# A change to a kernel

A Trainium2 kernel in Tile for eight cores. Each change is traced through the code before it is run; then its result is given, and at the end why.

## The inputs

From the reference program:

~~~python
kernel_name = 'mk_xattn_ffn_d1_seqx_r2_09bacb'
~~~

The reference program's inputs, by name, type and shape, before any split over the cores:

~~~text
x: bfloat16 [2, 2048, 512]
ctx_1024: bfloat16 [2, 128, 512]
L0_xattn_Wq: bfloat16 [512, 512]
L0_xattn_bq: bfloat16 [512]
L0_xattn_Wk: bfloat16 [512, 512]
L0_xattn_bk: bfloat16 [512]
L0_xattn_Wv: bfloat16 [512, 512]
L0_xattn_bv: bfloat16 [512]
L0_xattn_Wo: bfloat16 [512, 512]
L0_xattn_bo: bfloat16 [512]
L0_ffn_router_w: bfloat16 [16, 512]
L0_ffn_correction_bias: bfloat16 [16]
L0_ffn_gate_w: bfloat16 [16, 512, 128]
L0_ffn_up_w: bfloat16 [16, 512, 128]
L0_ffn_down_w: bfloat16 [16, 128, 512]
L0_ffn_shared_gate_w: bfloat16 [1024, 512]
L0_ffn_shared_up_w: bfloat16 [1024, 512]
L0_ffn_shared_down_w: bfloat16 [512, 1024]
~~~

## The kernel

This version passes the check below.

~~~python
import numpy as np
import ml_dtypes
import concourse.bass as bass
from concourse import mybir
from concourse.libnrt import PhysicalAddress
from concourse.replica_groups import get_dma_mask_from_physical, logical_to_physical_core_id
F32 = mybir.dt.float32
BF = mybir.dt.bfloat16
ALU = mybir.AluOpType
ACTF = mybir.ActivationFunctionType
AX = mybir.AxisListType
L = 2048
SCALE = 0.25 / 512.0
EPS = 1e-5
def input_shard_spec():
    return {
        "x": ("core_a", ("core_b", "hbm"), None),
        "ctx_1024": ("core_a", None, None),
    }
def _constants():
    n = np.arange(L)
    h = np.zeros(L)
    odd = n % 2 == 1
    h[odd] = (2.0 / L) / np.tan(np.pi * n[odd] / L)
    q = np.arange(128)
    idx = (128 * np.arange(16)[None, :, None] + q[None, None, :] - q[:, None, None]) % L
    t = -h[idx].astype(np.float32)
    hi = t.astype(ml_dtypes.bfloat16)
    lo = (t - hi.astype(np.float32)).astype(ml_dtypes.bfloat16)
    hilb = np.stack([hi, lo], 1).reshape(128, 2 * 2048)
    sel = np.zeros((2, 80, 3, 48))
    for r in range(8):
        b, qq = divmod(r, 4)
        for m in range(2):
            for c in range(5):
                g = (4 * qq - 1 + m + c) % 16
                for v, i in enumerate((g, 15 - g, (16 - g) % 16)):
                    sel[b, 10 * r + 5 * m + c, v, i] += 1
                    sel[b, 10 * r + 5 * m + c, v, [16 + i, 32 + i]] += 1 - 2 * m
    sel = sel.reshape(2 * 80, 144).astype(np.float32)
    pick = np.zeros((4, 16, 5))
    for qq in range(4):
        for a in range(5):
            pick[qq, (4 * qq - 1 + a) % 16, a] = 1
    pick = pick.reshape(64, 5).astype(ml_dtypes.bfloat16)
    return hilb, sel, pick
def kernel(tc, ins, outs):
    nc = tc.nc
    out = outs[0]
    groups = [list(range(8))]
    hilb_np, sel_np, pick_np = _constants()
    hilb_d = nc.inline_tensor(hilb_np, name="c_hilb")
    sel_d = nc.inline_tensor(sel_np, name="c_sel")
    pick_d = nc.inline_tensor(pick_np, name="c_pick")
    gsk = nc.dram_tensor("gsk", [128 * 770], F32)
    combd = nc.dram_tensor("combd", [16, 512], BF)
    pid_sp = nc.sync.partition_id()
    V, A, P, G, SP = nc.vector, nc.scalar, nc.tensor, nc.gpsimd, nc.sync
    from contextlib import ExitStack
    with ExitStack() as es:
        es.enter_context(tc.manual_schedule())
        wp = es.enter_context(tc.sbuf_pool(name="wp", bufs=1))
        ps = es.enter_context(tc.psum_pool(name="ps", bufs=1))
        natcm = tc.sbuf_pool(name="nat", bufs=1)
        nat = natcm.__enter__()
        EARLY = {"sg_n", "su_n", "sd_n", "hilb", "sk", "wk_t", "wq_t", "wv_t", "wqT", "gsb", "wo_t", "x_t", "xT",
                 "rsb", "nmb", "ahi", "alo", "khi", "klo", "k32", "ctxT", "ctx_t", "prodb", "prod", "lnb", "vocT2", "bo_b", "xcT", "s32", "v32", "vT"}
        def T(shape, dt, name, **kw):
            return (nat if name in EARLY else wp).tile(shape, dt, name=name, **kw)
        def PS(name, dt=F32, cols=512, tag="t"):
            return ps.tile([128, cols], dt, name=name, tag=tag, bufs=4)
        anti = T([128, 128], BF, "anti")
        ident = T([128, 128], BF, "ident")
        ident32 = T([128, 128], F32, "ident32")
        onehot = T([128, 10, 10], F32, "onehot")
        blk = T([16, 16, 16], F32, "blk")
        inv512b = T([128, 128], BF, "inv512b")
        ones32 = T([128, 16], F32, "ones32")
        inv512 = T([128, 1], F32, "inv512")
        epsc = T([128, 1], F32, "epsc")
        warm = T([128, 512], BF, "warm", tag="wv")
        V.memset(warm[:], 0.0)
        V.memset(epsc[:], EPS)
        V.memset(inv512b[:], 1.0 / 512)
        V.memset(inv512[:], 1.0 / 512)
        V.memset(ones32[:], 1.0)
        def pat(t, pattern, base, mult):
            G.memset(t, 0.0)
            G.affine_select(out=t, in_=t, compare_op=ALU.not_equal, fill=1.0, base=base, pattern=pattern,
                            channel_multiplier=mult)
        pat(anti[:], [[1, 128]], -127, 1)
        pat(ident[:], [[-1, 128]], 0, 1)
        pat(ident32[:], [[-1, 128]], 0, 1)
        pat(blk[:], [[-1, 16], [0, 16]], 0, 1)
        G.memset(onehot[:], 0.0)
        for c in range(10):
            G.memset(onehot[:, c, c:c + 1], 1.0)
        gsb = T([128, 768], F32, "gsb")
        G.memset(gsb[:, 0:128], 0.0)
        G.memset(gsb[:, 640:768], 0.0)
        dT = T([10, 256], F32, "dT")
        G.memset(dT[:, 128:129], 0.0)
        A.preload_act_table_set("natural_log_exp_and_others")
        ctx_t = T([128, 512], BF, "ctx_t")
        SP.dma_start(out=ctx_t[:], in_=ins["ctx_1024"][0])
        wk_t = T([128, 4, 512], BF, "wk_t", tag="re")
        SP.dma_start(out=wk_t[:], in_=ins["L0_xattn_Wk"][:, :].rearrange("(p k) n -> p k n", p=128))
        wq_t = T([128, 4, 512], BF, "wq_t")
        SP.dma_start(out=wq_t[:], in_=ins["L0_xattn_Wq"][:, :].rearrange("(p k) n -> p k n", p=128))
        bkv = T([128, 2, 4], BF, "bkv")
        A.dma_start(out=bkv[:, 0, :], in_=ins["L0_xattn_bk"][:].rearrange("(p j) -> p j", j=4))
        x_t = T([128, 4, 512], BF, "x_t")
        SP.dma_start(out=x_t[:], in_=ins["x"][0].rearrange("(i p) c -> p i c", p=128))
        A.dma_start(out=bkv[:, 1, :], in_=ins["L0_xattn_bv"][:].rearrange("(p j) -> p j", j=4))
        bo_c = T([128, 4], BF, "bo_c")
        A.dma_start(out=bo_c[:], in_=ins["L0_xattn_bo"][:].rearrange("(p k) -> p k", k=4))
        rw_n = T([16, 512], BF, "rw_n")
        A.dma_start(out=rw_n[:], in_=ins["L0_ffn_router_w"][:, :])
        wv_t = T([128, 4, 512], BF, "wv_t")
        SP.dma_start(out=wv_t[:], in_=ins["L0_xattn_Wv"][:, :].rearrange("(p k) n -> p k n", p=128))
        bo_b = T([128, 512], BF, "bo_b")
        SP.dma_start(out=bo_b[:], in_=ins["L0_xattn_bo"][:].partition_broadcast(128))
        wo_t = T([128, 4, 512], BF, "wo_t")
        SP.dma_start(out=wo_t[:], in_=ins["L0_xattn_Wo"][:, :].rearrange("(p k) n -> p k n", p=128))
        hilb = T([128, 2, 16, 128], BF, "hilb")
        SP.dma_start(out=hilb[:], in_=hilb_d[:, :].rearrange("p (h d r) -> p h d r", h=2, d=16))
        sel = T([80, 3, 48], F32, "sel")
        SP.dma_start(out=sel[:].rearrange("r v c -> r (v c)"), in_=sel_d[bass.ds(pid_sp // 4 * 80, 80), :])
        pick = T([16, 5], BF, "pick")
        SP.dma_start(out=pick[:], in_=pick_d[bass.ds(pid_sp % 4 * 16, 16), :])
        cb_b = T([128, 16], BF, "cb_b")
        SP.dma_start(out=cb_b[:], in_=ins["L0_ffn_correction_bias"][:].partition_broadcast(128))
        sg_n = T([128, 8, 512], BF, "sg_n")
        su_n = T([128, 8, 512], BF, "su_n")
        sd_n = T([128, 4, 1024], BF, "sd_n")
        sg_v = ins["L0_ffn_shared_gate_w"][:, :].rearrange("(j q) c -> q j c", q=128)
        su_v = ins["L0_ffn_shared_up_w"][:, :].rearrange("(j q) c -> q j c", q=128)
        SP.dma_start(out=sg_n[:, 0:4], in_=sg_v[:, 0:4])
        def rsqrt(dst, var, name, n, scale=1.0):
            ln = T([128, n], F32, name, **({"tag": "rc"} if n == 512 else {}))
            A.activation(ln[:], var, ACTF.Ln, bias=epsc[:], scale=scale)
            A.activation(dst, ln[:], ACTF.Exp, scale=-0.5)
        def cols4(w, k, j):
            return w[:, k, :].rearrange("p (q j) -> p j q", j=4)[:, j, :]
        def csplit(w, k):
            return w.rearrange("t (p k) -> t k p", k=4)[:, k, :]
        pwarm = PS("p_warm", tag="acc")
        for i in range(5):
            P.matmul(pwarm[:], warm[:, 0:128], warm[:], start=True, stop=True)
        p1 = PS("p_ctx", BF, 1024)
        for k in range(4):
            P.transpose(p1[:, 128 * k:128 * k + 128], csplit(ctx_t[:], k), anti[:])
        ctxT = T([128, 4, 128], BF, "ctxT")
        V.tensor_copy(ctxT[:], p1[:, 0:512].rearrange("p (k s) -> p k s", k=4))
        for i in range(4):
            P.matmul(pwarm[:, 0:256], warm[:, 0:128], warm[:, 0:256], start=True, stop=True)
        bkv32 = T([128, 2, 4], F32, "bkv32")
        V.tensor_copy(bkv32[:, 0], bkv[:, 0])
        pk = PS("p_k")
        for j in range(4):
            for k in range(4):
                P.matmul(pk[:, 128 * j:128 * j + 128], cols4(wk_t, k, j), ctxT[:, k, :], start=k == 0, stop=k == 3)
        k32 = T([128, 4, 128], F32, "k32", tag="ra")
        V.tensor_tensor(k32[:], pk[:].rearrange("p (j s) -> p j s", j=4),
                        bkv32[:, 0, :].unsqueeze(2).to_broadcast([128, 4, 128]), ALU.add)
        khi = T([128, 4, 128], BF, "khi")
        A.copy(khi[:], k32[:])
        klo = T([128, 4, 128], BF, "klo")
        V.tensor_tensor(klo[:], k32[:], khi[:], ALU.subtract)
        wqT = T([128, 4, 4, 128], BF, "wqT")
        for h in range(2):
            pw = PS(f"p_wq{h}", BF, 1024)
            for jj in range(2):
                for k in range(4):
                    o = 128 * (4 * jj + k)
                    P.transpose(pw[:, o:o + 128], cols4(wq_t, k, 2 * h + jj), ident[:])
            (A.copy, V.tensor_copy)[h](wqT[:, 2 * h:2 * h + 2], pw[:].rearrange("p (j k c) -> p j k c", j=2, k=4))
        xT = T([128, 4, 512], BF, "xT")
        st1 = T([128, 4, 6], F32, "st1")
        mv1 = T([128, 4, 2], F32, "mv1")
        for i in range(2):
            V.bn_stats(st1[:, i, :], x_t[:, i, :])
        for h in range(2):
            px = PS(f"p_x{h}", BF, 1024, tag="acc")
            for kk in range(2):
                for i in range(4):
                    o = 512 * kk + 128 * i
                    P.transpose(px[:, o:o + 128], csplit(x_t[:, i, :], 2 * h + kk), ident[:])
            A.copy(xT[:, 2 * h:2 * h + 2, :], px[:].rearrange("p (k t) -> p k t", k=2))
        for i in range(2, 4):
            V.bn_stats(st1[:, i, :], x_t[:, i, :])
        for i in range(4):
            V.bn_aggr(mv1[:, i, :], st1[:, i, :])
        nmean = T([128, 4], BF, "nmean")
        V.tensor_scalar(nmean[:], mv1[:, :, 0], -1.0, None, ALU.mult)
        rs1 = T([128, 4], F32, "rs1")
        pa = PS("p_a")
        for k in range(4):
            for j in range(4):
                P.matmul(pa[:, 128 * k:128 * k + 128], wqT[:, j, k, :], khi[:, j, :], start=j == 0, stop=False)
                P.matmul(pa[:, 128 * k:128 * k + 128], wqT[:, j, k, :], klo[:, j, :], start=False, stop=j == 3)
        ahi = T([128, 4, 128], BF, "ahi")
        pav = pa[:].rearrange("p (k s) -> p k s", k=4)
        A.copy(ahi[:], pav)
        rsqrt(rs1[:], mv1[:, :, 1], "rs1l", 4)
        alo = T([128, 4, 128], BF, "alo")
        V.tensor_tensor(alo[:], pav, ahi[:], ALU.subtract)
        rs1h = T([128, 2, 4], BF, "rs1h")
        V.tensor_copy(rs1h[:, 0], rs1[:])
        V.tensor_tensor(rs1h[:, 1], rs1[:], rs1h[:, 0], ALU.subtract)
        asum32 = T([128, 128], F32, "asum32")
        V.tensor_reduce(asum32[:], pa[:].rearrange("p (k s) -> p s k", k=4), AX.X, ALU.add)
        asum = T([128, 128], BF, "asum")
        V.tensor_copy(asum[:], asum32[:])
        pgs = [PS(f"p_g{v}") for v in range(2)]
        halves = [slice(256 * v, 256 * v + 256) for v in range(2)]
        for v in range(2):
            for k in range(4):
                P.matmul(pgs[v][:, 0:256], ahi[:, k, :], xT[:, k, halves[v]], start=k == 0, stop=False)
        pmb = PS("p_mb", tag="acc")
        for i in range(4):
            P.matmul(pmb[:, 128 * i:128 * i + 128], nmean[:, i:i + 1].to_broadcast([128, 128]), ident[:], start=True, stop=True)
        nmb = T([128, 512], BF, "nmb")
        A.copy(nmb[:], pmb[:])
        prs = PS("p_rs", tag="acc")
        for i in range(4):
            for h in range(2):
                P.matmul(prs[:, 128 * i:128 * i + 128], rs1h[:, h, i:i + 1].to_broadcast([128, 128]), ident[:], start=h == 0, stop=h == 1)
        rsb = T([128, 512], F32, "rsb", tag="rc")
        A.copy(rsb[:], prs[:])
        gdst = gsk[0:128 * 768].rearrange("(s f) -> s f", f=768)
        for v in range(2):
            for k in range(4):
                P.matmul(pgs[v][:, 0:256], alo[:, k, :], xT[:, k, halves[v]], start=False, stop=False)
            P.matmul(pgs[v][:, 0:256], asum[:], nmb[:, halves[v]], start=False, stop=True)
            V.tensor_tensor(gsb[:, 128 + 256 * v:384 + 256 * v], pgs[v][:, 0:256], rsb[:, halves[v]], ALU.mult)
            SP.dma_start(out=gdst[:, 384 * v:384 * v + 384], in_=gsb[:, 384 * v:384 * v + 384])
        sk = T([128, 2, 640], F32, "sk")
        SP.dma_start(out=sk[:, 0, :], in_=bass.AP(gsk, 127, [[767, 128], [1, 640]]))
        SP.dma_start(out=sk[:, 1, :], in_=bass.AP(gsk, 1, [[769, 128], [1, 640]]))
        xb = T([128, 4, 512], F32, "xb")
        for i in range(4):
            G.tensor_tensor(xb[:, i, :], x_t[:, i, :], bo_b[:], ALU.add)
        xcT = T([128, 4, 512], BF, "xcT", tag="re")
        for k in range(4):
            G.tensor_tensor(xcT[:, k, :], xT[:, k, :], nmb[:], ALU.add)
        SP.dma_start(out=sg_n[:, 4:8], in_=sg_v[:, 4:8])
        SP.dma_start(out=su_n[:, 0:4], in_=su_v[:, 0:4])
        ga, ua, da = [], [], []
        def load_experts(q, upto):
            es_ = slice(4 * q, 4 * q + 4)
            if len(ga) <= q:
                ga.append(T([128, 4, 4, 128], BF, f"ga{q}"))
                SP.dma_start(out=ga[q][:], in_=ins["L0_ffn_gate_w"][es_].rearrange("e (p k) h -> p e k h", p=128))
                ua.append(T([128, 4, 4, 128], BF, f"ua{q}"))
                SP.dma_start(out=ua[q][:], in_=ins["L0_ffn_up_w"][es_].rearrange("e (p k) h -> p e k h", p=128))
            if upto == 3:
                da.append(T([128, 4, 512], BF, f"da{q}"))
                SP.dma_start(out=da[q][:], in_=ins["L0_ffn_down_w"][es_].rearrange("e h c -> h e c"))
        sgT = T([128, 8, 4, 128], BF, "sgT")
        suT = T([128, 8, 4, 128], BF, "suT")
        sdT = T([128, 8, 512], BF, "sdT")
        def shared_batch(n, ev):
            w, h = divmod(n, 4)
            pp = PS(f"p_s{n}", BF, 1024, tag="acc")
            for jj in range(2):
                for k in range(4):
                    o = 128 * (4 * jj + k)
                    j = 2 * h + jj
                    src = sd_n[:, k, 128 * j:128 * j + 128] if w == 2 else csplit((sg_n, su_n)[w][:, j, :], k)
                    P.transpose(pp[:, o:o + 128], src, ident[:])
            if w == 2:
                ev(sdT[:, 2 * h:2 * h + 2, :], pp[:].rearrange("p (j c) -> p j c", j=2))
            else:
                ev((sgT, suT)[w][:, 2 * h:2 * h + 2], pp[:].rearrange("p (j k c) -> p j k c", j=2, k=4))
        V.tensor_copy(bkv32[:, 1], bkv[:, 1])
        pv = PS("p_v", tag="acc")
        for j in range(4):
            for k in range(4):
                P.matmul(pv[:, 128 * j:128 * j + 128], cols4(wv_t, k, j), ctxT[:, k, :], start=k == 0, stop=k == 3)
        rwc = T([16, 512], F32, "rwc", tag="rd")
        rsum = T([16, 2], F32, "rsum")
        A.activation(rwc[:], rw_n[:], ACTF.Identity, accum_out=rsum[:, 0:1])
        A.mul(rsum[:, 1:2], rsum[:, 0:1], -1.0 / 512)
        A.activation(rwc[:], rw_n[:], ACTF.Identity, bias=rsum[:, 1:2])
        rwh = T([16, 2, 512], BF, "rwh")
        A.copy(rwh[:, 0], rwc[:])
        v32 = T([128, 4, 128], F32, "v32", tag="rb")
        V.tensor_tensor(v32[:], pv[:].rearrange("p (j s) -> p j s", j=4),
                        bkv32[:, 1, :].unsqueeze(2).to_broadcast([128, 4, 128]), ALU.add)
        vT = T([128, 2, 4, 128], BF, "vT")
        V.tensor_copy(vT[:, 0], v32[:])
        V.tensor_tensor(vT[:, 1], v32[:], vT[:, 0], ALU.subtract)
        V.tensor_tensor(rwh[:, 1], rwc[:], rwh[:, 0], ALU.subtract)
        shared_batch(0, A.copy)
        pvo = PS("p_vo", tag="acc")
        for h in range(2):
            for j in range(4):
                P.matmul(pvo[:], vT[:, h, j, :], wo_t[:, j, :], start=h == 0 and j == 0, stop=h == 1 and j == 3)
        prw = PS("p_rw", BF, 1024, tag="acc")
        for h in range(2):
            for k in range(4):
                P.transpose(prw[:, 64 * h + 16 * k:64 * h + 16 * k + 16], csplit(rwh[:, h, :], k), ident[0:16, 0:16])
        rwT = T([128, 2, 4, 16], BF, "rwT")
        A.copy(rwT[:].rearrange("p h k e -> p (h k e)"), prw[:, 0:128])
        vo = T([128, 512], BF, "vo", tag="wv")
        A.copy(vo[:], pvo[:])
        st2 = T([128, 4, 6], F32, "st2")
        mv2 = T([128, 4, 2], F32, "mv2")
        for i in range(4):
            V.bn_stats(st2[:, i, :], xb[:, i, :])
        vst = T([128, 6], F32, "vst")
        vmv = T([128, 2], F32, "vmv")
        V.bn_stats(vst[:], pvo[:])
        V.bn_aggr(vmv[:], vst[:])
        voc = T([128, 512], BF, "voc")
        vocl = T([128, 512], BF, "vocl")
        V.tensor_scalar(voc[:], pvo[:], vmv[:, 0:1], None, ALU.subtract)
        V.scalar_tensor_tensor(vocl[:], pvo[:], vmv[:, 0:1], voc[:], ALU.subtract, ALU.subtract)
        plog = PS("p_log")
        plv = plog[:, 0:64].rearrange("p (i e) -> p i e", i=4)
        for h in range(2):
            for k in range(4):
                P.matmul(plv, bo_c[:, k:k + 1].to_broadcast([128, 128]),
                         rwT[:, h, k, :].unsqueeze(1).to_broadcast([128, 4, 16]), start=h == 0 and k == 0, stop=False)
        for i in range(4):
            for h in range(2):
                for k in range(4):
                    P.matmul(plog[:, 16 * i:16 * i + 16], xT[:, k, 128 * i:128 * i + 128], rwT[:, h, k, :], start=False, stop=False)
        pd = PS("p_d")
        for c in range(10):
            o = 128 * (c % 5)
            P.matmul(pd[0:10, 0:128], onehot[:, c, :], sk[:, c // 5, o:o + 128], start=c == 0, stop=c == 9)
        V.tensor_copy(dT[:, 0:128], pd[0:10, 0:128])
        V.tensor_copy(dT[:, 129:256], pd[0:10, 127:0:-1])
        pvt = PS("p_vt", BF, 1024, tag="acc")
        for h in range(2):
            for k in range(4):
                P.transpose(pvt[:, 512 * h + 128 * k:512 * h + 128 * k + 128], csplit((voc, vocl)[h][:], k), ident[:])
        vocT2 = T([128, 2, 4, 128], BF, "vocT2")
        A.mul(vocT2[:, 0].rearrange("p k s -> p (k s)"), pvt[:, 0:512], 2.0)
        V.tensor_scalar(vocT2[:, 1].rearrange("p k s -> p (k s)"), pvt[:, 512:1024], 2.0, None, ALU.mult)
        pgq = PS("p_gq")
        hl = [(h, g, k) for (h, g) in ((0, 0), (0, 1), (1, 0)) for k in range(4)]
        for k in range(4):
            P.matmul(pgq[:], vocT2[:, 0, k, :], xT[:, k, :], start=k == 0, stop=False)
        def value_products():
            pq = PS("p_q", tag="acc")
            for k in range(4):
                P.matmul(pgq[:], vocT2[:, 1, k, :], xT[:, k, :], start=False, stop=False)
            for n, (h, g, k) in enumerate(hl):
                P.matmul(pq[:, 0:128], vocT2[:, h, k, :], vocT2[:, g, k, :], start=n == 0, stop=n == 11)
            for h in range(2):
                for k in range(4):
                    P.matmul(pq[:, 128:129], vocT2[:, h, k, :], bo_c[:, k:k + 1], start=h == 0 and k == 0, stop=h == 1 and k == 3)
            for n, (h, g, k) in enumerate(hl):
                P.matmul(pq[:, 144:160], vocT2[:, h, k, :], rwT[:, g, k, :], start=n == 0, stop=n == 11)
            return pq
        def value_tail(pq):
            qh = T([128, 2, 128], BF, "qh")
            V.tensor_scalar(qh[:, 0], pq[:, 0:128], 0.25, None, ALU.mult)
            V.scalar_tensor_tensor(qh[:, 1], pq[:, 0:128], 0.25, qh[:, 0], ALU.mult, ALU.subtract)
            vbo2 = T([128, 1], F32, "vbo2")
            V.tensor_copy(vbo2[:], pq[:, 128:129])
            vorw = T([128, 2, 16], BF, "vorw")
            V.tensor_scalar(vorw[:, 0], pq[:, 144:160], 0.5, None, ALU.mult)
            V.scalar_tensor_tensor(vorw[:, 1], pq[:, 144:160], 0.5, vorw[:, 0], ALU.mult, ALU.subtract)
            return qh, vbo2, vorw
        dall = T([80, 256], F32, "dall")
        with tc.collective(replica_groups=groups, shared_outs=[dall[:]], sems=1) as cc:
            (recv,) = cc.sems
            inc = cc.remote_dma_broadcast_einops(dall[:], dT[:], remote_sem=recv, repeat="R p c -> S (R p) c")
            cc.wait_inc(recv, inc, acquire=[dall[:]])
        for i in range(4):
            V.bn_aggr(mv2[:, i, :], st2[:, i, :])
        bst = T([128, 6], F32, "bst")
        bmv = T([128, 2], F32, "bmv")
        V.bn_stats(bst[:], bo_b[:])
        V.bn_aggr(bmv[:], bst[:])
        mv2h = T([128, 2, 4], BF, "mv2h")
        V.tensor_copy(mv2h[:, 0], mv2[:, :, 1])
        V.tensor_tensor(mv2h[:, 1], mv2[:, :, 1], mv2h[:, 0], ALU.subtract)
        boc = T([128, 4], F32, "boc")
        V.tensor_scalar(boc[:], bo_c[:], bmv[:, 0:1], None, ALU.subtract)
        gate = T([1, 4], F32, "gate")
        SP.dma_start(out=gate[:], in_=dall[0:1, 0:4])
        SP.dma_start(out=su_n[:, 4:8], in_=su_v[:, 4:8])
        SP.dma_start(out=sd_n[:], in_=ins["L0_ffn_shared_down_w"][:, :].rearrange("(m p) h -> p m h", p=128))
        load_experts(0, 2)
        shared_batch(1, A.copy)
        shared_batch(2, A.copy)
        zf = T([128, 2, 32], BF, "zf")
        pz, py = PS("p_z"), PS("p_y")
        for (t, c0, c1) in ((pz, 16, 48), (py, 0, 16)):
            for n, (v, lo, wd) in enumerate(((0, 0, 128), (2, 0, 1), (1, 128, 128))):
                P.matmul(t[0:wd, 0:c1 - c0], dall[:, lo:lo + wd], sel[:, v, c0:c1], start=n == 0, stop=n == 2 and t is pz)
        V.tensor_copy(zf[:, 0], pz[:, 0:32])
        V.tensor_tensor(zf[:, 1], pz[:, 0:32], zf[:, 0], ALU.subtract)
        for (hz, hh) in ((0, 0), (0, 1), (1, 0)):
            for d in range(16):
                P.matmul(py[:, 0:16], hilb[:, hh, d, :], zf[:, hz, 16 - d:32 - d], start=False, stop=hz == 1 and d == 15)
        corr = T([128, 16], F32, "corr")
        V.tensor_copy(corr[:], py[:, 0:16])
        pc = PS("p_c")
        pyv = pc[0:16, 0:128]
        P.transpose(pyv, corr[:], ident32[:])
        cT = T([16, 128], F32, "cT")
        NEG = -3.0e38
        cand = T([16, 16], F32, "cand")
        tmp1 = T([16, 128], F32, "tmp1")
        V.max(cand[:, 0:8], pyv)
        V.match_replace(tmp1[:], cand[:, 0:8], pyv, NEG)
        V.max(cand[:, 8:16], tmp1[:])
        cb = T([16, 16, 16], F32, "cb")
        V.tensor_tensor(cb[:], cand[:].unsqueeze(1).to_broadcast([16, 16, 16]), blk[:], ALU.mult)
        shared_batch(3, A.copy)
        A.copy(cT[:], pyv)
        shared_batch(4, A.copy)
        pt = PS("p_t")
        P.matmul(pt[0:16, 0:256], ones32[0:16, 0:16], cb[:].rearrange("p a b -> p (a b)"), start=True, stop=True)
        v16 = T([16, 16], F32, "v16")
        tmp2 = T([16, 256], F32, "tmp2")
        nmx = T([16, 1], F32, "nmx")
        e15 = T([16, 15], F32, "e15")
        den = T([16, 1], F32, "den")
        eall = T([16, 128], F32, "eall")
        rden = T([16, 1], F32, "rden")
        wsel = T([16, 128], F32, "wsel")
        wbf = T([16, 2, 128], BF, "wbf")
        V.max(v16[:, 0:8], pt[0:16, 0:256])
        V.match_replace(tmp2[:], v16[:, 0:8], pt[0:16, 0:256], NEG)
        V.tensor_scalar(nmx[:], v16[:, 0:1], -SCALE, None, ALU.mult)
        V.max(v16[:, 8:16], tmp2[:])
        A.activation(eall[:], cT[:], ACTF.Exp, bias=nmx[:], scale=SCALE)
        A.activation(e15[:], v16[:, 0:15], ACTF.Exp, bias=nmx[:], scale=SCALE, accum_out=den[:])
        V.scalar_tensor_tensor(wsel[:], cT[:], v16[:, 14:15], eall[:], ALU.is_ge, ALU.mult)
        V.reciprocal(rden[:], den[:])
        V.tensor_scalar(wbf[:, 0], wsel[:], rden[:], None, ALU.mult)
        V.scalar_tensor_tensor(wbf[:, 1], wsel[:], rden[:], wbf[:, 0], ALU.mult, ALU.subtract)
        pq = value_products()
        shared_batch(5, A.copy)
        w1 = T([1, 2, 640], BF, "w1")
        for h in range(2):
            pwa, pwb = PS(f"p_wa{h}", tag="t" if h == 0 else "acc"), PS(f"p_wb{h}", tag="t" if h == 0 else "acc")
            for a in range(5):
                dst = pwa[0:1, 128 * a:128 * a + 128] if a < 3 else pwb[0:1, 128 * a - 384:128 * a - 256]
                P.matmul(dst, pick[:, a:a + 1], wbf[:, h], start=True, stop=True)
            V.tensor_copy(w1[:, h, 0:384], pwa[0:1, 0:384])
            A.copy(w1[:, h, 384:640], pwb[0:1, 0:256])
        qh, vbo2, vorw = value_tail(pq)
        sTf = T([128, 2, 512], BF, "sTf")
        sT, sTl = sTf[:, 0], sTf[:, 1]
        w1a = w1[:]
        for h in range(2):
            (SP, A)[h].dma_start(out=sTf[:, h], in_=bass.AP(w1a.tensor, w1a.offset + 640 * h + 1, [[w1a.ap[0][0], 1], [1, 128], [1, 512]]))
        load_experts(0, 3)
        for q in range(1, 4):
            load_experts(q, 3)
        for n in range(6, 12):
            shared_batch(n, A.copy if n % 2 else V.tensor_copy)
        pe2 = PS("p_e2")
        for i in range(4):
            for h in range(2):
                P.matmul(pe2[:, 128 * i:128 * i + 128], mv2h[:, h, i:i + 1].to_broadcast([128, 128]), ident[:], start=i == 0 and h == 0, stop=False)
        px1 = [PS(f"p_x1{k}", tag="acc") for k in range(4)]
        for k in range(2):
            P.matmul(px1[k][:], ident[:], xcT[:, k, :], start=True, stop=False)
        P.matmul(pgq[:], qh[:, 0, :], sT, start=False, stop=False)
        P.matmul(pgq[:], qh[:, 1, :], sT, start=False, stop=False)
        P.matmul(pgq[:], qh[:, 0, :], sTl, start=False, stop=True)
        for k in range(2, 4):
            P.matmul(px1[k][:], ident[:], xcT[:, k, :], start=True, stop=False)
        for k in (3, 0, 1, 2):
            P.matmul(px1[k][:], csplit(voc[:], k), sT, start=False, stop=True)
        prodb = T([128, 512], BF, "prodb")
        prod = T([128, 512], F32, "prod", tag="rb")
        s32 = T([128, 512], F32, "s32", tag="ra")
        G.tensor_tensor(s32[:], sT, sTl, ALU.add)
        V.scalar_tensor_tensor(prodb[:], pgq[:], vbo2[:], sT, ALU.add, ALU.mult)
        V.scalar_tensor_tensor(prod[:], pgq[:], vbo2[:], s32[:], ALU.add, ALU.mult)
        P.matmul(pe2[:], inv512b[:], prodb[:], start=False, stop=True)
        for i in range(4):
            for n, (a, h) in enumerate(((sT, 0), (sT, 1), (sTl, 0))):
                P.matmul(plog[:, 16 * i:16 * i + 16], a[:, 128 * i:128 * i + 128], vorw[:, h, :], start=False, stop=False)
        for i in range(4):
            P.matmul(plog[:, 64 + i:65 + i], prod[:, 128 * i:128 * i + 128], inv512[:], start=False, stop=i == 3)
        x1f = T([128, 512], F32, "x1f", tag="rd")
        A.activation(x1f[:], px1[3][:], ACTF.Identity, bias=boc[:, 3:4])
        pwarm2 = PS("p_warm2", tag="t")
        rstdb = T([128, 512], F32, "rstdb")
        rsqrt(rstdb[:], pe2[:], "lnb", 512)
        vcol = T([128, 4], F32, "vcol")
        V.tensor_tensor(vcol[:], plog[:, 64:68], mv2[:, :, 1], ALU.add)
        xhT = T([128, 4, 512], BF, "xhT")
        for i in range(6):
            P.matmul(pwarm2[:, 0:256], ident[:], xcT[:, 0, 0:256], start=True, stop=True)
        G.tensor_tensor(xhT[:, 3, :], x1f[:], rstdb[:], ALU.mult)
        for k in range(3):
            V.scalar_tensor_tensor(xhT[:, k, :], px1[k][:], boc[:, k:k + 1], rstdb[:], ALU.add, ALU.mult)
        rs2 = T([128, 4], F32, "rs2")
        rsqrt(rs2[:], vcol[:], "rs2l", 4)
        A.preload_act_table_set("silu_and_others")
        route = []
        def R(eng, fn, *a, **kw):
            route.append(lambda: getattr(eng, fn)(*a, **kw))
        lg = T([128, 4, 16], F32, "lg")
        th = T([128, 4, 16], F32, "th")
        sc = T([128, 4, 16], F32, "sc")
        R(V, "tensor_tensor", lg[:], plv, rs2[:].unsqueeze(2).to_broadcast([128, 4, 16]), ALU.mult)
        R(A, "activation", th[:], lg[:], ACTF.Tanh, scale=0.5)
        R(V, "tensor_scalar", sc[:], th[:], 0.5, 0.5, ALU.mult, ALU.add)
        cb32 = T([128, 16], F32, "cb32")
        R(V, "tensor_copy", cb32[:], cb_b[:])
        sb = T([128, 4, 16], F32, "sb")
        R(V, "tensor_tensor", sb[:], sc[:], cb32[:].unsqueeze(1).to_broadcast([128, 4, 16]), ALU.add)
        def second(src, n, name):
            v = src.rearrange("p n (a b) -> p n a b", a=2)
            mx = T([128, n, 2], F32, name + "mx")
            mn = T([128, n, 2], F32, name + "mn")
            R(V, "tensor_tensor", mx[:], v[:, :, :, 0], v[:, :, :, 1], ALU.max)
            R(V, "tensor_tensor", mn[:], v[:, :, :, 0], v[:, :, :, 1], ALU.min)
            t1 = T([128, n], F32, name + "t1")
            a = T([128, n], F32, name + "a")
            b = T([128, n], F32, name + "b")
            R(V, "tensor_tensor", t1[:], mx[:, :, 0], mx[:, :, 1], ALU.max)
            R(V, "tensor_tensor", a[:], mx[:, :, 0], mx[:, :, 1], ALU.min)
            R(V, "tensor_tensor", b[:], mn[:, :, 0], mn[:, :, 1], ALU.max)
            R(V, "tensor_tensor", a[:], a[:], b[:], ALU.max)
            return t1, a
        t1, t2 = second(sb[:].rearrange("p i (g e) -> p (i g) e", g=4), 16, "ra")
        gs = T([128, 16], F32, "gs")
        R(V, "tensor_tensor", gs[:], t1[:], t2[:], ALU.add)
        _, g2 = second(gs[:].rearrange("p (i g) -> p i g", g=4), 4, "rb")
        gm = T([128, 4, 4], F32, "gm")
        R(V, "tensor_tensor", gm[:], gs[:].rearrange("p (i g) -> p i g", g=4), g2[:].unsqueeze(2).to_broadcast([128, 4, 4]), ALU.is_ge)
        R(V, "tensor_scalar", gm[:], gm[:], -1.0, 1.0e30, ALU.add, ALU.mult)
        msk = T([128, 4, 16], F32, "msk")
        R(V, "tensor_tensor", msk[:].rearrange("p i (g e) -> p (i g) e", g=4), sb[:].rearrange("p i (g e) -> p (i g) e", g=4),
          gm[:].rearrange("p i g -> p (i g)").unsqueeze(2).to_broadcast([128, 16, 4]), ALU.add)
        m8 = T([128, 4, 8], F32, "m8")
        for i in range(4):
            R(V, "max", m8[:, i, :], msk[:, i, :])
        wv = T([128, 4, 16], F32, "wv")
        R(V, "tensor_tensor", wv[:], msk[:], m8[:, :, 3:4].to_broadcast([128, 4, 16]), ALU.is_ge)
        R(V, "tensor_tensor", wv[:], wv[:], sc[:], ALU.mult)
        ws = T([128, 4], F32, "ws")
        R(V, "tensor_reduce", ws[:], wv[:], AX.X, ALU.add)
        R(V, "tensor_scalar", ws[:], ws[:], 1e-20, None, ALU.add)
        R(V, "reciprocal", ws[:], ws[:])
        comb = T([128, 4, 16], F32, "comb")
        R(V, "tensor_tensor", comb[:], wv[:], ws[:].unsqueeze(2).to_broadcast([128, 4, 16]), ALU.mult)
        cmT = T([16, 512], BF, "cmT")
        state = {}
        def comb_out():
            pcm = PS("p_cm")
            for i in range(4):
                P.transpose(pcm[0:16, 128 * i:128 * i + 128], comb[:, i, :], ident32[:])
            A.copy(cmT[:], pcm[0:16, :])
            SP.dma_start(out=combd[:, :], in_=cmT[:])
            for q in range(2):
                SP.dma_start(out=cbb[:, 8 * q:8 * q + 8, :], in_=combd[8 * q:8 * q + 8, :].partition_broadcast(128))
        natcm.__exit__(None, None, None)
        lp = es.enter_context(tc.sbuf_pool(name="lp", bufs=1, reuse_waits="tile"))
        hp = es.enter_context(tc.sbuf_pool(name="hp", bufs=3, reuse_waits="tile"))
        cbb = lp.tile([128, 16, 512], BF, name="cbb")
        SPLIT = 12
        GROUPS = ((0, 256), (256, 384), (384, 512))
        work = [(n, 0, 512) for n in range(SPLIT)]
        for (a, b) in GROUPS:
            work += [(n, a, b) for n in range(SPLIT, 24)]
        landed = []
        for (a, b) in GROUPS:
            for (c0, c1) in ((0, 512),) if b < 512 else ((0, 256), (256, 512)):
                landed.append((a, b, c0, c1, lp.tile([128, 7, (b - a) // 128, c1 - c0], BF, name=f"landed{a}_{c0}")))
                G.memset(landed[-1][4][:].rearrange("p r i c -> p (r i c)"), 0.0)
        cc = es.enter_context(tc.collective(replica_groups=groups, shared_outs=[t[4][:] for t in landed], sems=len(landed)))
        acc = [PS(f"acc{i}", tag="acc") for i in range(4)]
        def weights(n):
            if n < 8:
                return sgT[:, n], suT[:, n], sdT[:, n, :]
            e = n - 8
            return ga[e // 4][:, e % 4], ua[e // 4][:, e % 4], da[e // 4][:, e % 4, :]
        def gate_up(idx):
            n, a, b = work[idx]
            w = b - a
            gw, uw, _ = weights(n)
            if w == 512:
                pgt, put = PS(f"pg{idx}"), PS(f"pu{idx}")
                pgt, put = pgt[:], put[:]
            else:
                pgu = PS(f"pgu{idx}")
                pgt, put = pgu[:, 0:w], pgu[:, 256:256 + w]
            order = [(pgt, gw, k) for k in range(4)] + [(put, uw, k) for k in range(4)]
            if idx == 0:
                order = [(t, m, k) for k in range(4) for (t, m) in ((pgt, gw), (put, uw))]
            for (t, m, k) in order:
                P.matmul(t, m[:, k, :], xhT[:, k, a:b], start=k == 0, stop=k == 3)
            sl = hp.tile([128, 512], F32, name="sl")
            A.activation(sl[:, 0:w], pgt, ACTF.Silu)
            hh = hp.tile([128, 512], BF, name="hh", bufs=4)
            if n < 8:
                V.tensor_tensor(hh[:, 0:w], put, sl[:, 0:w], ALU.mult)
            else:
                h0 = hp.tile([128, 512], BF, name="h0")
                V.tensor_tensor(h0[:, 0:w], put, sl[:, 0:w], ALU.mult)
                V.tensor_tensor(hh[:, 0:w], h0[:, 0:w], cbb[:, n - 8, a:b], ALU.mult)
            return hh
        of = out[:, :, :].rearrange("b (q i p) c -> p (b q) i c", i=4, p=128)
        def down(idx, hh):
            n, a, b = work[idx]
            dw = weights(n)[2]
            for i in range(a // 128, b // 128):
                P.matmul(acc[i][:], hh[:, 128 * i - a:128 * i - a + 128], dw, start=n == 0, stop=n == 23)
            if n < 23:
                return
            for g, (a0, _, c0, c1, dst) in enumerate(landed):
                if a0 == a:
                    send(g, a // 128, b // 128, c0, c1, dst)
        def send(g, lo, hi, c0, c1, dst):
            w = c1 - c0
            og = lp.tile([128, hi - lo, w], BF, name=f"og{g}")
            for i in range(lo, hi):
                V.tensor_tensor(og[:, i - lo, :], acc[i][:, c0:c1], xb[:, i, c0:c1], ALU.add)
            for arm in tc.SwitchCoreId([mybir.EngineType.Pool], n=128):
                rank = arm.logical % 8
                phys = [logical_to_physical_core_id(arm.logical - rank + r, arm.node_id_4) % 128 for r in range(8)]
                masks = [get_dma_mask_from_physical(phys[r], phys[0]) for r in range(8)]
                home = PhysicalAddress.from_phys(phys[0], node_id=arm.node_id_4)
                if rank == 0:
                    cc.wait_entry_barrier(synchronizes=[dst[:]])
                    cc.wait_inc(cc.sems[g], sum(bin(m).count("1") for m in masks[1:]), acquire=[dst[:]])
                else:
                    cc.remote_dma(dst[:, rank - 1].rearrange("p i c -> p (i c)"), og[:].rearrange("p i c -> p (i c)"),
                                  remote_sem=cc.sems[g], pid=home.pnc, routing_id=home.rid, dma_engine_mask=masks[rank])
            for i in range(lo, hi):
                SP.dma_start(out=of[:, 0, i, c0:c1], in_=og[:, i - lo, :])
            for i in range(lo, hi):
                SP.dma_start(out=of[:, 1:5, i, c0:c1], in_=dst[:, 0:4, i - lo, :])
                SP.dma_start(out=of[:, 5:8, i, c0:c1], in_=dst[:, 4:7, i - lo, :])
        route[0]()
        pending = [(0, gate_up(0))]
        route[1]()
        ri = 2
        for idx in range(1, len(work)):
            for f in route[ri:ri + 10]:
                f()
            ri += 10
            if idx == 2:
                for i in range(4):
                    P.matmul(acc[i][:], sT[:, 128 * i:128 * i + 128], vo[:], start=False, stop=False)
            if idx == 5:
                comb_out()
            pending.append((idx, gate_up(idx)))
            lag = 1 if work[idx][2] - work[idx][1] == 512 else 2
            while len(pending) > lag:
                down(*pending.pop(0))
        for one in pending:
            down(*one)
~~~

## The check

Each version is built for the chip and then run in the instruction-level simulator with its race detector on. The run must end, and the outputs must be finite and agree with the reference within bounds. A version can fail by a data race, a semaphore race, a deadlock, NaN or inf, wrong values, a read of memory that it has not written, or a refusal by the build. The simulator fills memory that was never written with NaN and refuses most reads of bytes that still belong to an earlier tile. Tile gives a tile its slot at its first write; tiles of one tag take their slots in the order in which the code first writes them, while other ready work may be reordered; a deadlock over slots is found when the kernel is built.

## Change 1, to the kernel above

~~~diff
--- before.py
+++ after.py
@@ -235,6 +235,7 @@
             P.matmul(pgs[v][:, 0:256], asum[:], nmb[:, halves[v]], start=False, stop=True)
             V.tensor_tensor(gsb[:, 128 + 256 * v:384 + 256 * v], pgs[v][:, 0:256], rsb[:, halves[v]], ALU.mult)
             SP.dma_start(out=gdst[:, 384 * v:384 * v + 384], in_=gsb[:, 384 * v:384 * v + 384])
+        SP.dma_start(out=sg_n[:, 4:8], in_=sg_v[:, 4:8])
         sk = T([128, 2, 640], F32, "sk")
         SP.dma_start(out=sk[:, 0, :], in_=bass.AP(gsk, 127, [[767, 128], [1, 640]]))
         SP.dma_start(out=sk[:, 1, :], in_=bass.AP(gsk, 1, [[769, 128], [1, 640]]))
@@ -244,8 +245,8 @@
         xcT = T([128, 4, 512], BF, "xcT", tag="re")
         for k in range(4):
             G.tensor_tensor(xcT[:, k, :], xT[:, k, :], nmb[:], ALU.add)
-        SP.dma_start(out=sg_n[:, 4:8], in_=sg_v[:, 4:8])
         SP.dma_start(out=su_n[:, 0:4], in_=su_v[:, 0:4])
+        SP.dma_start(out=su_n[:, 4:8], in_=su_v[:, 4:8])
         ga, ua, da = [], [], []
         def load_experts(q, upto):
             es_ = slice(4 * q, 4 * q + 4)
@@ -260,9 +261,9 @@
         sgT = T([128, 8, 4, 128], BF, "sgT")
         suT = T([128, 8, 4, 128], BF, "suT")
         sdT = T([128, 8, 512], BF, "sdT")
-        def shared_batch(n, ev):
+        def shared_batch(n, ev, tag="acc"):
             w, h = divmod(n, 4)
-            pp = PS(f"p_s{n}", BF, 1024, tag="acc")
+            pp = PS(f"p_s{n}", BF, 1024, tag=tag)
             for jj in range(2):
                 for k in range(4):
                     o = 128 * (4 * jj + k)
@@ -340,14 +341,15 @@
         vocT2 = T([128, 2, 4, 128], BF, "vocT2")
         A.mul(vocT2[:, 0].rearrange("p k s -> p (k s)"), pvt[:, 0:512], 2.0)
         V.tensor_scalar(vocT2[:, 1].rearrange("p k s -> p (k s)"), pvt[:, 512:1024], 2.0, None, ALU.mult)
+        shared_batch(1, A.copy)
         pgq = PS("p_gq")
         hl = [(h, g, k) for (h, g) in ((0, 0), (0, 1), (1, 0)) for k in range(4)]
         for k in range(4):
             P.matmul(pgq[:], vocT2[:, 0, k, :], xT[:, k, :], start=k == 0, stop=False)
+        for k in range(4):
+            P.matmul(pgq[:], vocT2[:, 1, k, :], xT[:, k, :], start=False, stop=False)
         def value_products():
             pq = PS("p_q", tag="acc")
-            for k in range(4):
-                P.matmul(pgq[:], vocT2[:, 1, k, :], xT[:, k, :], start=False, stop=False)
             for n, (h, g, k) in enumerate(hl):
                 P.matmul(pq[:, 0:128], vocT2[:, h, k, :], vocT2[:, g, k, :], start=n == 0, stop=n == 11)
             for h in range(2):
@@ -384,23 +386,23 @@
         V.tensor_scalar(boc[:], bo_c[:], bmv[:, 0:1], None, ALU.subtract)
         gate = T([1, 4], F32, "gate")
         SP.dma_start(out=gate[:], in_=dall[0:1, 0:4])
-        SP.dma_start(out=su_n[:, 4:8], in_=su_v[:, 4:8])
         SP.dma_start(out=sd_n[:], in_=ins["L0_ffn_shared_down_w"][:, :].rearrange("(m p) h -> p m h", p=128))
         load_experts(0, 2)
-        shared_batch(1, A.copy)
-        shared_batch(2, A.copy)
         zf = T([128, 2, 32], BF, "zf")
         pz, py = PS("p_z"), PS("p_y")
-        for (t, c0, c1) in ((pz, 16, 48), (py, 0, 16)):
+        def sel_sums(t, c0, c1, own):
             for n, (v, lo, wd) in enumerate(((0, 0, 128), (2, 0, 1), (1, 128, 128))):
-                P.matmul(t[0:wd, 0:c1 - c0], dall[:, lo:lo + wd], sel[:, v, c0:c1], start=n == 0, stop=n == 2 and t is pz)
+                P.matmul(t[0:wd, 0:c1 - c0], dall[:, lo:lo + wd], sel[:, v, c0:c1], start=n == 0 and own, stop=n == 2 and own)
+        sel_sums(pz, 16, 48, True)
         V.tensor_copy(zf[:, 0], pz[:, 0:32])
         V.tensor_tensor(zf[:, 1], pz[:, 0:32], zf[:, 0], ALU.subtract)
-        for (hz, hh) in ((0, 0), (0, 1), (1, 0)):
-            for d in range(16):
-                P.matmul(py[:, 0:16], hilb[:, hh, d, :], zf[:, hz, 16 - d:32 - d], start=False, stop=hz == 1 and d == 15)
+        for d in range(16):
+            P.matmul(py[:, 0:32].rearrange("p (h i) -> p h i", h=2), hilb[:, 0, d, :], zf[:, :, 16 - d:32 - d], start=d == 0, stop=False)
+        sel_sums(py, 0, 16, False)
+        for d in range(16):
+            P.matmul(py[:, 0:16], hilb[:, 1, d, :], zf[:, 0, 16 - d:32 - d], start=False, stop=d == 15)
         corr = T([128, 16], F32, "corr")
-        V.tensor_copy(corr[:], py[:, 0:16])
+        V.tensor_reduce(corr[:], py[:, 0:32].rearrange("p (h i) -> p i h", h=2), AX.X, ALU.add)
         pc = PS("p_c")
         pyv = pc[0:16, 0:128]
         P.transpose(pyv, corr[:], ident32[:])
@@ -413,9 +415,10 @@
         V.max(cand[:, 8:16], tmp1[:])
         cb = T([16, 16, 16], F32, "cb")
         V.tensor_tensor(cb[:], cand[:].unsqueeze(1).to_broadcast([16, 16, 16]), blk[:], ALU.mult)
+        shared_batch(2, A.copy)
+        A.copy(cT[:], pyv)
         shared_batch(3, A.copy)
-        A.copy(cT[:], pyv)
-        shared_batch(4, A.copy)
+        shared_batch(4, V.tensor_copy)
         pt = PS("p_t")
         P.matmul(pt[0:16, 0:256], ones32[0:16, 0:16], cb[:].rearrange("p a b -> p (a b)"), start=True, stop=True)
         v16 = T([16, 16], F32, "v16")
@@ -427,6 +430,8 @@
         rden = T([16, 1], F32, "rden")
         wsel = T([16, 128], F32, "wsel")
         wbf = T([16, 2, 128], BF, "wbf")
+        shared_batch(5, A.copy)
+        pq = value_products()
         V.max(v16[:, 0:8], pt[0:16, 0:256])
         V.match_replace(tmp2[:], v16[:, 0:8], pt[0:16, 0:256], NEG)
         V.tensor_scalar(nmx[:], v16[:, 0:1], -SCALE, None, ALU.mult)
@@ -437,8 +442,6 @@
         V.reciprocal(rden[:], den[:])
         V.tensor_scalar(wbf[:, 0], wsel[:], rden[:], None, ALU.mult)
         V.scalar_tensor_tensor(wbf[:, 1], wsel[:], rden[:], wbf[:, 0], ALU.mult, ALU.subtract)
-        pq = value_products()
-        shared_batch(5, A.copy)
         w1 = T([1, 2, 640], BF, "w1")
         for h in range(2):
             pwa, pwb = PS(f"p_wa{h}", tag="t" if h == 0 else "acc"), PS(f"p_wb{h}", tag="t" if h == 0 else "acc")
@@ -447,59 +450,66 @@
                 P.matmul(dst, pick[:, a:a + 1], wbf[:, h], start=True, stop=True)
             V.tensor_copy(w1[:, h, 0:384], pwa[0:1, 0:384])
             A.copy(w1[:, h, 384:640], pwb[0:1, 0:256])
-        qh, vbo2, vorw = value_tail(pq)
         sTf = T([128, 2, 512], BF, "sTf")
         sT, sTl = sTf[:, 0], sTf[:, 1]
         w1a = w1[:]
         for h in range(2):
             (SP, A)[h].dma_start(out=sTf[:, h], in_=bass.AP(w1a.tensor, w1a.offset + 640 * h + 1, [[w1a.ap[0][0], 1], [1, 128], [1, 512]]))
+        qh, vbo2, vorw = value_tail(pq)
         load_experts(0, 3)
         for q in range(1, 4):
             load_experts(q, 3)
-        for n in range(6, 12):
-            shared_batch(n, A.copy if n % 2 else V.tensor_copy)
+        for n in range(6, 11):
+            shared_batch(n, V.tensor_copy if n % 2 else A.copy)
         pe2 = PS("p_e2")
         for i in range(4):
             for h in range(2):
                 P.matmul(pe2[:, 128 * i:128 * i + 128], mv2h[:, h, i:i + 1].to_broadcast([128, 128]), ident[:], start=i == 0 and h == 0, stop=False)
-        px1 = [PS(f"p_x1{k}", tag="acc") for k in range(4)]
-        for k in range(2):
-            P.matmul(px1[k][:], ident[:], xcT[:, k, :], start=True, stop=False)
         P.matmul(pgq[:], qh[:, 0, :], sT, start=False, stop=False)
         P.matmul(pgq[:], qh[:, 1, :], sT, start=False, stop=False)
         P.matmul(pgq[:], qh[:, 0, :], sTl, start=False, stop=True)
-        for k in range(2, 4):
+        px1 = [None] * 4
+        def x1_mm(k):
+            px1[k] = PS(f"p_x1{k}", tag="acc")
             P.matmul(px1[k][:], ident[:], xcT[:, k, :], start=True, stop=False)
-        for k in (3, 0, 1, 2):
             P.matmul(px1[k][:], csplit(voc[:], k), sT, start=False, stop=True)
+        x1_mm(3)
         prodb = T([128, 512], BF, "prodb")
         prod = T([128, 512], F32, "prod", tag="rb")
         s32 = T([128, 512], F32, "s32", tag="ra")
+        x1f = T([128, 512], F32, "x1f", tag="rd")
+        V.scalar_tensor_tensor(prodb[:], pgq[:], vbo2[:], sT, ALU.add, ALU.mult)
         G.tensor_tensor(s32[:], sT, sTl, ALU.add)
-        V.scalar_tensor_tensor(prodb[:], pgq[:], vbo2[:], sT, ALU.add, ALU.mult)
+        A.activation(x1f[:], px1[3][:], ACTF.Identity, bias=boc[:, 3:4])
+        shared_batch(11, A.copy, "t")
+        P.matmul(pe2[:], inv512b[:], prodb[:], start=False, stop=True)
+        for k in range(3):
+            x1_mm(k)
+        rstdb = T([128, 512], F32, "rstdb")
+        rsqrt(rstdb[:], pe2[:], "lnb", 512)
+        A.preload_act_table_set("silu_and_others")
         V.scalar_tensor_tensor(prod[:], pgq[:], vbo2[:], s32[:], ALU.add, ALU.mult)
-        P.matmul(pe2[:], inv512b[:], prodb[:], start=False, stop=True)
+        prodh = T([128, 2, 512], BF, "prodh")
+        V.tensor_copy(prodh[:, 0], prod[:])
         for i in range(4):
             for n, (a, h) in enumerate(((sT, 0), (sT, 1), (sTl, 0))):
                 P.matmul(plog[:, 16 * i:16 * i + 16], a[:, 128 * i:128 * i + 128], vorw[:, h, :], start=False, stop=False)
-        for i in range(4):
-            P.matmul(plog[:, 64 + i:65 + i], prod[:, 128 * i:128 * i + 128], inv512[:], start=False, stop=i == 3)
-        x1f = T([128, 512], F32, "x1f", tag="rd")
-        A.activation(x1f[:], px1[3][:], ACTF.Identity, bias=boc[:, 3:4])
-        pwarm2 = PS("p_warm2", tag="t")
-        rstdb = T([128, 512], F32, "rstdb")
-        rsqrt(rstdb[:], pe2[:], "lnb", 512)
-        vcol = T([128, 4], F32, "vcol")
-        V.tensor_tensor(vcol[:], plog[:, 64:68], mv2[:, :, 1], ALU.add)
         xhT = T([128, 4, 512], BF, "xhT")
-        for i in range(6):
-            P.matmul(pwarm2[:, 0:256], ident[:], xcT[:, 0, 0:256], start=True, stop=True)
         G.tensor_tensor(xhT[:, 3, :], x1f[:], rstdb[:], ALU.mult)
         for k in range(3):
             V.scalar_tensor_tensor(xhT[:, k, :], px1[k][:], boc[:, k:k + 1], rstdb[:], ALU.add, ALU.mult)
+        G.tensor_tensor(prodh[:, 1], prod[:], prodh[:, 0], ALU.subtract)
+        vcol = T([128, 4], F32, "vcol")
         rs2 = T([128, 4], F32, "rs2")
-        rsqrt(rs2[:], vcol[:], "rs2l", 4)
-        A.preload_act_table_set("silu_and_others")
+        mhalf = T([128, 4], F32, "mhalf")
+        G.memset(mhalf[:], -0.5)
+        def token_scale():
+            for i in range(4):
+                for h in range(2):
+                    P.matmul(plog[:, 64 + i:65 + i], prodh[:, h, 128 * i:128 * i + 128], inv512b[:, 0:1], start=False, stop=i == 3 and h == 1)
+            V.tensor_tensor(vcol[:], plog[:, 64:68], mv2[:, :, 1], ALU.add)
+            V.tensor_scalar(vcol[:], vcol[:], EPS, None, ALU.add)
+            G.tensor_tensor(rs2[:], vcol[:], mhalf[:], ALU.pow)
         route = []
         def R(eng, fn, *a, **kw):
             route.append(lambda: getattr(eng, fn)(*a, **kw))
@@ -568,12 +578,12 @@
         work = [(n, 0, 512) for n in range(SPLIT)]
         for (a, b) in GROUPS:
             work += [(n, a, b) for n in range(SPLIT, 24)]
-        landed = []
-        for (a, b) in GROUPS:
-            for (c0, c1) in ((0, 512),) if b < 512 else ((0, 256), (256, 512)):
-                landed.append((a, b, c0, c1, lp.tile([128, 7, (b - a) // 128, c1 - c0], BF, name=f"landed{a}_{c0}")))
-                G.memset(landed[-1][4][:].rearrange("p r i c -> p (r i c)"), 0.0)
-        cc = es.enter_context(tc.collective(replica_groups=groups, shared_outs=[t[4][:] for t in landed], sems=len(landed)))
+        PIECES = [(0, 256, 0, 512), (256, 384, 0, 512), (384, 512, 0, 256), (384, 512, 256, 512)]
+        landed = [lp.tile([128, 7, (b - a) // 128, c1 - c0], BF, name=f"landed{a}_{c0}") for (a, b, c0, c1) in PIECES]
+        def memsets():
+            for t in landed:
+                G.memset(t[:].rearrange("p r i c -> p (r i c)"), 0.0)
+        cc = es.enter_context(tc.collective(replica_groups=groups, shared_outs=[t[:] for t in landed], sems=len(landed)))
         acc = [PS(f"acc{i}", tag="acc") for i in range(4)]
         def weights(n):
             if n < 8:
@@ -597,7 +607,10 @@
                 P.matmul(t, m[:, k, :], xhT[:, k, a:b], start=k == 0, stop=k == 3)
             sl = hp.tile([128, 512], F32, name="sl")
             A.activation(sl[:, 0:w], pgt, ACTF.Silu)
-            hh = hp.tile([128, 512], BF, name="hh", bufs=4)
+            if a == 384:
+                hh = hp.tile([128, 128], BF, name="hq", bufs=24 - SPLIT)
+            else:
+                hh = hp.tile([128, 512], BF, name="hh", bufs=4)
             if n < 8:
                 V.tensor_tensor(hh[:, 0:w], put, sl[:, 0:w], ALU.mult)
             else:
@@ -609,18 +622,31 @@
         def down(idx, hh):
             n, a, b = work[idx]
             dw = weights(n)[2]
+            if a == 384:
+                late.append((hh, dw))
+                P.matmul(accl[0][:, 0:256], hh[:, 0:128], dw[:, 0:256], start=n == SPLIT, stop=n == 23)
+                if n == 23:
+                    send(2, [accl[0][:, 0:256]])
+                    for m, (h, d) in enumerate(late):
+                        P.matmul(accl[1][:, 0:256], h[:, 0:128], d[:, 256:512], start=m == 0, stop=m == len(late) - 1)
+                    send(3, [accl[1][:, 0:256]])
+                return
             for i in range(a // 128, b // 128):
-                P.matmul(acc[i][:], hh[:, 128 * i - a:128 * i - a + 128], dw, start=n == 0, stop=n == 23)
-            if n < 23:
-                return
-            for g, (a0, _, c0, c1, dst) in enumerate(landed):
-                if a0 == a:
-                    send(g, a // 128, b // 128, c0, c1, dst)
-        def send(g, lo, hi, c0, c1, dst):
-            w = c1 - c0
-            og = lp.tile([128, hi - lo, w], BF, name=f"og{g}")
+                P.matmul(acc[i][:], hh[:, 128 * i - a:128 * i - a + 128], dw, start=n == 0, stop=n == 23 or (i == 3 and n == SPLIT - 1))
+            if n == SPLIT - 1:
+                V.tensor_tensor(xb[:, 3, :], acc[3][:], xb[:, 3, :], ALU.add)
+                accl.append(PS("accl0", tag="acc"))
+            if n == 23:
+                send(0 if a == 0 else 1, [acc[i][:] for i in range(a // 128, b // 128)])
+                if a == 256:
+                    accl.append(PS("accl1", tag="acc"))
+        late, accl = [], []
+        def send(g, src):
+            a, b, c0, c1 = PIECES[g]
+            lo, hi, dst = a // 128, b // 128, landed[g]
+            og = lp.tile([128, hi - lo, c1 - c0], BF, name=f"og{g}")
             for i in range(lo, hi):
-                V.tensor_tensor(og[:, i - lo, :], acc[i][:, c0:c1], xb[:, i, c0:c1], ALU.add)
+                V.tensor_tensor(og[:, i - lo, :], src[i - lo], xb[:, i, c0:c1], ALU.add)
             for arm in tc.SwitchCoreId([mybir.EngineType.Pool], n=128):
                 rank = arm.logical % 8
                 phys = [logical_to_physical_core_id(arm.logical - rank + r, arm.node_id_4) % 128 for r in range(8)]
@@ -635,20 +661,19 @@
             for i in range(lo, hi):
                 SP.dma_start(out=of[:, 0, i, c0:c1], in_=og[:, i - lo, :])
             for i in range(lo, hi):
-                SP.dma_start(out=of[:, 1:5, i, c0:c1], in_=dst[:, 0:4, i - lo, :])
-                SP.dma_start(out=of[:, 5:8, i, c0:c1], in_=dst[:, 4:7, i - lo, :])
-        route[0]()
+                SP.dma_start(out=of[:, 1:8, i, c0:c1], in_=dst[:, :, i - lo, :])
         pending = [(0, gate_up(0))]
-        route[1]()
-        ri = 2
+        token_scale()
+        memsets()
+        ri = 0
         for idx in range(1, len(work)):
-            for f in route[ri:ri + 10]:
+            for f in route[ri:ri + 10] if idx > 1 else ():
                 f()
-            ri += 10
+                ri += 1
             if idx == 2:
                 for i in range(4):
                     P.matmul(acc[i][:], sT[:, 128 * i:128 * i + 128], vo[:], start=False, stop=False)
-            if idx == 5:
+            if idx == 6:
                 comb_out()
             pending.append((idx, gate_up(idx)))
             lag = 1 if work[idx][2] - work[idx][1] == 512 else 2
~~~

### Trace

1. Hunks in order.
- `sg_n[:, 4:8]` load moves before `sk`; `su_n[:, 4:8]` load moves up.
- `shared_batch` gains `tag`.
- Batch 1 moves before `pgq`; the four `vocT2[:, 1]` matmuls leave `value_products`.
- `py` becomes 32 columns plus a reduce into `corr`; batches 2, 3 and 5 and `value_products` move.
- `value_tail` follows the `sTf` DMAs; batches 6–10 swap engines.
- `px1` is built lazily; batch 11 uses tag "t"; `p_warm2` goes.
- New `prodh`, `mhalf`, `token_scale`, with `pow` on `G`.
- `landed` memsets become `memsets()`, called after the collective is entered.
- New `hq` tiles, `accl`, `late`; `acc[3]` folds into `xb[:, 3]`.
- Output DMAs merge; route steps start at idx 2, `comb_out` runs at idx 6.

2. Weight loads. Batch 1 has w=0, h=1, so j=2,3 and it reads `sg_n[:, 2:4]`, written by the first load `sg_n[:, 0:4]`. Batches 2,3 read j=4..7 (moved load), 4,5 read `su_n[:, 0:4]`, 6,7 `su_n[:, 4:8]`, and 8–11 `sd_n`. Every DMA is written before its reader.

3. `py`. At d=0, `start=d == 0` on columns 0:32 clears the bank and writes hi·zf0 into 0:16 and hi·zf1 into 16:32. d=1..15 accumulate. `sel_sums(py, 0, 16, False)` adds to 0:16, its bits already set; the `t[0:1]` row adds likewise. Then lo·zf0 adds to 0:16. The reduce over h gives hi·zf0+lo·zf0+sel+hi·zf1, the old sum. The matmuls into columns 16:32 carry no stop; the last matmul into the bank does (`d == 15`), and the Trainium skill's PSUM page says `last_mm` has no observable effect on hardware. The value is right.

4. Tag "t", four slots. `plog` and `pgq` live long. `pz`,`py` take two; `pc` and `pt` take slots freed by `zf` and `corr`. `p_wa0`,`p_wb0`, then `pe2`, then `p_s11` give plog, pgq, pe2, p_s11: exactly four. `pg0` and `pu0` then need slots of p_s11, pgq or pe2; each last reader (`A.copy`, `prod`, `lnb`) is issued earlier and waits for no later matmul. `pg1`,`pu1` come while `plog` is still live, since `route[0]` now runs at idx 2. Three slots remain: one is free, and pg0 returns after Silu 0. No cycle.

5. Tag "acc". p_s2..p_s5, p_q, p_wa1, p_wb1: p_q is held until `value_tail`, whose readers need no later PE work. p_s6..10 rotate, then px1[3],0,1,2 fill four. `acc[0..3]` first write at `down(0)` in idx 1 with start=True; px1 is freed by `x1f` and the `xhT` writes. `acc[3]` is last read at n=11 by the `xb[:, 3]` add. `accl0` is first written at (12,384,512), after acc[3] is released and after `send(0)` and `send(1)`. `accl1` follows with acc[0..2] also free. Closed.

6. Late numbers. `acc[3]` gets n=0..11 plus `sT`·`vo` at idx 2; `xb[:, 3]` takes that sum. `accl[0]` starts at n==12 and stops at 23 for columns 0:256; `accl[1]` replays all 12 pairs for 256:512. `hq` has bufs 24−12=12, so no hq tile is recycled while in `late`. `send(2)` and `send(3)` have lo=3, `src[0]` of 256 columns. Correct.

7. `token_scale`. `plog[:, 64+i]` with start=False lands on bits cleared by the first `plv` matmul; h=0 overwrites, h=1 adds. EPS is added once, then −0.5 power: same as Ln/Exp. `prodh` is in `wp`, so closing `nat` does not take it. Operands of the `G` op are SBUF. Whether `pow` exists there, the Trainium skill does not say.

8. Route. The slice is taken once, then `ri` grows: 0–9 at idx 2, 10–19 at 3, 20–29 at 4, 30 (`comb`) at 5; `comb_out` at 6; `cbb` first read at idx 8. Tile `wv` shares a slot with `vo`; it is written at idx 4, after `vo` is read at idx 2. Fine.

9. Space, per partition with 32-byte rounding. `nat`: 32768+5120+4096·7 (re, wq_t, wv_t, wqT, wo_t, x_t, xT)+3072+2048+1024+4096+2048+2048+1024+2048+2048+1024+2048 = 89088. `wp`: experts 49152, shared transposes 24576, xb 8192, xhT 4096, w1 2560, eight 2048-scale items and the small ones give about 119504 with `prodh`. Total about 208592, against about 208 KiB (about 212,800). It fits. `lp`+`hp` at about 65 KiB replace `nat`.

10. Collective. Before, each `G.memset(landed...)` preceded `es.enter_context(tc.collective(..., shared_outs=...))`. Now the collective is entered first, then `gate_up(0)`, `token_scale()`, and only then `memsets()`. Could a peer's write meet the memset? Ranks 1–7 write rank 0's `dst[:, rank - 1]` by `cc.remote_dma`. The only thing by which rank 0 tells peers that the buffer is ready is the entry of the collective. The first collective, over `dall`, shows that entry works with no earlier local write, so entry itself gives the buffer away. Rank 0's `cc.wait_entry_barrier` and `cc.wait_inc` make rank 0 wait; they tell peers nothing about the memset.

11. Is there another edge? `dst` is read by the SP DMAs only after `acquire`; that orders the read, not memset against arriving data. In time the sends come some 24 units later, so values would probably be right, yet an ordering by luck is none to a race detector. The point at which the ready signal is emitted is not printed; a signal emitted after the memsets would close this.

12. Output merge: `of[:, 1:8]` and `dst[:, :, i - lo, :]` are both [128, 7, c]. Fine.

13. Weighing: arithmetic, slots, space and moved reads close. The one open place is the memset of shared buffers after the collective's entry, a local write unordered with remote writes to the same SBUF bytes. The forecast is a data race there, with a real chance of passing if the ready signal is emitted later.

Verdict before the run: it fails with a data race (chance of passing: 45 in 100).

### Result

The version failed with a data race.

~~~text
concourse.bass_interp.WorkerRaceCondition: Worker process crashed during simulation: 1 (exit code 1)
Worker 1 raised bass_rust.RaceCondition: Multi-core race on landed0_0_934: prior op issued by core 0, current op issued by core 2 (detected on core 0)
WRITE(landed0_0_934) without proper synchronization with prior op WRITE(landed0_0_934) which is core 0 Pool instruction #41, but this WRITE is only synchronized with core 0 Pool instructions through #36.
Prior Instruction I-969 :  PL Memset wait:S[DMAHOSTGEN2_88]>=16 out=[dt.bfloat16@landed0_0_934_set:[[7168, 128], [1, 7168]]] mode=Const constant=0  update:S[Pool_88]++1 layer=timed_kernel
Current Instruction I-1474 :  PL RemoteDMAHostgenTriggerAnt wait:S[monotonic_255]>=R[Pool_monotonic_255_cnt] out=[dt.bfloat16@landed0_0_934_set+1024:[[7168, 128], [1, 1024]]] in=[dt.bfloat16@og0_1463_set:[[1024, 128], [1, 1024]]] local_sem_update=SyncUpdate(sync_type='semaphore', id=121, ant_name='DMAHOSTGEN3_88', update_mode='sem-add-imm', update_value=16, update_reg=None) dma_engine_masks=[65535] alu_ops=[0] n_srcs=[1] n_dsts=[1] dst_core_ids=[4] dst_routing_ids=[0] dst_write_sems=[102] dst_write_sem_names=['collective_1_88'] src_core_ids=[256] src_read_sems=[256] src_read_sem_names=['']  la [cut]
Prior Instruction Traceback:
File "kernel.py", line 667, in kernel
memsets()
File "kernel.py", line 585, in memsets
G.memset(t[:].rearrange("p r i c -> p (r i c)"), 0.0)
Current Instruction Traceback:
File "kernel.py", line 681, in kernel
down(*pending.pop(0))
File "kernel.py", line 640, in down
send(0 if a == 0 else 1, [acc[i][:] for i in range(a // 128, b // 128)])
~~~

## Trying a fix

Step 10 found this fault. The memset of `landed0_0_934`, Pool instruction #41 on core 0, is unordered with the remote write I-1474 that core 2 issues, synchronized only through #36. The repair enters the collective after `memsets()`, keeping the memsets late.

~~~diff
--- before.py
+++ after.py
@@ -584,5 +584,4 @@
             for t in landed:
                 G.memset(t[:].rearrange("p r i c -> p (r i c)"), 0.0)
-        cc = es.enter_context(tc.collective(replica_groups=groups, shared_outs=[t[:] for t in landed], sems=len(landed)))
         acc = [PS(f"acc{i}", tag="acc") for i in range(4)]
         def weights(n):
@@ -666,4 +665,5 @@
         token_scale()
         memsets()
+        cc = es.enter_context(tc.collective(replica_groups=groups, shared_outs=[t[:] for t in landed], sems=len(landed)))
         ri = 0
         for idx in range(1, len(work)):
~~~

The four memsets now precede the entry that gives the `landed` buffers away, the order the passing kernel had. `send` looks up `cc` only when called, well after the new entry, and the pools are still entered before it. No tile or count changes. The risk is a second fault hidden behind the race, in `accl`, the `hq` tiles or the merged output DMA; steps 5, 6 and 12 find none. Chance of passing: 85 in 100.

The patched version passed the check.

The pass confirms that the order of `memsets()` and the entry decides the race, and no second fault shows in the check; the patched version was not run on a chip. The patch cures the fault, since the shared buffers are given away only after they are filled. It gives up the early entry, which now follows `token_scale()` and `memsets()`. The late memsets and the rest of the change stay.

## Why change 1 failed

The message and the pass together show the rule: unless something else orders a local write with the peers' writes, what a peer may assume of a `shared_outs` buffer is fixed at the collective's entry, likely by its ready signal. A local write after the entry that nothing else orders with the peers' writes races with them. Before the change each `G.memset(landed[-1][4]...)` stood before `tc.collective`.

On a chip only the checker is likely to object: the first send follows some 24 work units later, although nothing printed enforces that (not run).

The trace in hindsight. Step 10 decided it, and step 11 rightly refused to take timing as an order. Step 10 is false at "`cc.wait_inc` make rank 0 wait": by default it executes nothing itself; later accesses of `dst` wait for the count. Step 9 is false at "eight 2048-scale items": five have 2048 bytes (tag `rd`, `rwh`, `sTf`, `rstdb`, `prodh`). The space verdict stands.

That "entry itself gives the buffer away" was an inference from the `dall` collective; the message confirms the missing edge, and the pass bears it out. The doubt on `pow`, left open in step 7, is settled for the build and the simulator: the patched version keeps that line and passed.

To carry over. When a local write of a collective's `shared_outs` buffer or the `tc.collective` entry is moved, check that the write still stands before the entry, or that something else orders it with the peers' writes, such as a wait for their counts through `acquire=`; a long stretch of work before the peers' sends is not an order.
